# A change to a kernel

A Trainium2 kernel in raw Bass. Each change is traced through the code before it is run; then its result is given, and at the end why.

## The inputs

From the reference program:

~~~python
kernel_name = 'mk_cond_seq_d2_seqx_r2_4d7d4a'
~~~

The reference program's inputs, by name, type and shape:

~~~text
x: float32 [8, 1024, 512]
cond_2048: float32 [8, 1024]
itok_S_0_1023: int32 [1024]
mask_BxSx1_fk1: float32 [8, 1024, 1]
L0_cond_ln_w: float32 [512]
L0_cond_ln_b: float32 [512]
L0_cond_Wq: float32 [512, 512]
L0_cond_bq: float32 [512]
L0_cond_Wk: float32 [512, 512]
L0_cond_bk: float32 [512]
L0_cond_Wv: float32 [512, 512]
L0_cond_bv: float32 [512]
L0_cond_W_emb: float32 [1024, 1024]
L0_cond_b_emb: float32 [1024]
L0_cond_ln2_w: float32 [512]
L0_cond_ln2_b: float32 [512]
L0_cond_W_out: float32 [512, 512]
L0_cond_b_out: float32 [512]
L1_cond_W_ada: float32 [1024, 1536]
L1_cond_b_ada: float32 [1536]
L1_cond_gamma: float32 [512]
L1_cond_beta: float32 [512]
L1_cond_W_in: float32 [512, 2048]
L1_cond_conv_w: float32 [1024, 1, 4]
L1_cond_conv_b: float32 [1024]
L1_cond_W_xp: float32 [1024, 96]
L1_cond_W_dt: float32 [64, 1024]
L1_cond_b_dt: float32 [1024]
L1_cond_A_log: float32 [1024, 16]
L1_cond_D_param: float32 [1024]
L1_cond_W_out: float32 [1024, 512]
~~~

## The kernel

This version passes the check below. Parts that the changes do not touch are left out, as marked.

~~~python
from contextlib import ExitStack
import concourse.bass as bass
from concourse import mybir
F32 = mybir.dt.float32
I32 = mybir.dt.int32
ALU = mybir.AluOpType
ACT = mybir.ActivationFunctionType
AX = mybir.AxisListType
P = 128
BATCH, SEQ, DIM = 8, 1024, 512
HEADS = 8
HEAD = DIM // HEADS
EMB = 1024
INNER, STATE, RANK, TAPS = 1024, 16, 64, 4
# ... lines 15 to 17 left out
KI = INNER // P
KE = EMB // P
NT = SEQ // P
CHUNK = 512
CT = CHUNK // P
CHUNKS = SEQ // CHUNK
XD = RANK + 2 * STATE
DMA = 16
VECTORS = [("L0_cond_ln_w", KD), ("L0_cond_ln_b", KD), ("L0_cond_bk", KD), ("L0_cond_ln2_w", KD), ("L0_cond_ln2_b", KD),
           ("L0_cond_b_emb", 2 * KD), ("L1_cond_b_ada", 2 * KD), ("L1_cond_gamma", KD), ("L1_cond_beta", KD),
           ("L1_cond_conv_b", KI), ("L1_cond_b_dt", KI), ("L1_cond_D_param", KI)]
COLUMN = {name: sum(n for _, n in VECTORS[:i]) for i, (name, _) in enumerate(VECTORS)}
VROWS = sum(n for _, n in VECTORS)
# ... lines 31 to 35 left out
TR_USES = 4 * NT
TR = {"z": 0, "y": 8, "q": 16, "k": 24}
TR_LAST = {"y": 0}
MM_RING, TR_RING = 4, 2
RING = 4
# ... lines 41 to 46 stand in the diff
        for _ in range(n):
            i = seen.get(stage, 0)
            uses[stage, i], seen[stage] = len(uses), i + 1
    return uses
FRONT = work_order(("h", KD), ("xm", KI), ("xd", 1), ("C", 1), ("dt", KI))
PREPARE = (("h", KD), ("xm", KI), ("z", 1), ("xd", 1), ("z", 2), ("C", 1), ("dt", 4), ("z", 2), ("dt", 4), ("z", 3))
# ... lines 53 to 56 left out
CHUNK_ORDER = work_order(("h", KD), ("xm", KI), ("xd", 1), ("C", 1), ("dt", KI), ("init", KI), ("z", KI), ("y", KI))
# ... lines 58 to 65 left out
def need(eng, semaphore, value):
    if not (isinstance(value, int) and value <= 0):
        eng.wait_ge(semaphore, value)
# ... lines 69 to 78 left out
def cond_mamba_kernel(nc, a):
# ... lines 80 to 85 left out
    g.b_dram = scratch("b_rows", [BATCH * CHUNKS, STATE, CHUNK])
    with ExitStack() as whole:
        def sb(name, shape, dt=F32):
            return whole.enter_context(nc.sbuf_tensor(name, shape, dt))
        g.banks = [whole.enter_context(nc.psum_tensor(f"bank{i}", [P, 512], F32)) for i in range(8)]
# ... lines 91 to 94 left out
        g.decay = sb("decay", [P, KI, STATE])
        g.taps = sb("taps", [P, KI, TAPS])
# ... lines 97 to 100 left out
        g.rows = sb("rows1", [P, CT, DIM])
# ... lines 102 to 105 left out
        g.rows_loaded, g.stats, g.aggr, g.var_ready, g.rs_ready, g.normed = (
            whole.enter_context(nc.semaphore(n)) for n in ("rows1_loaded", "stats1", "aggr1", "var1_ready", "rs1_ready", "normed1"))
        with ExitStack() as weights:
            def sl(name, shape):
                return weights.enter_context(nc.sbuf_tensor(name, shape, F32))
            g.w_qkv = {"q": g.rows, "k": sl("w_k", [P, KD, DIM]), "v": sl("w_v", [P, KD, DIM])}
# ... lines 112 to 126 left out
def column(g, name, k):
    return g.cols[:, COLUMN[name] + k:COLUMN[name] + k + 1]
def moments(nc, src, raw, mv, var, stats, aggr, var_ready, n, apart):
    for t in range(NT):
        nc.vector.bn_stats(raw[:, t, :], src[:, t, :]).then_inc(stats, 1)
    need(nc.vector, stats, NT * n + NT)
    nc.vector.sem_inc(apart, 1)
# ... lines 134 to 136 left out
    nc.vector.tensor_scalar(var[:, :], mv[:, :, 1], EPS, None, ALU.add).then_inc(var_ready, 1)
def normed(nc, src, mv, rs, ready):
    for t in range(NT):
        nc.vector.tensor_scalar(src[:, t, :], src[:, t, :], mv[:, t, 0:1], rs[:, t:t + 1], ALU.subtract, ALU.mult).then_inc(ready, 1)
def vector_wide(g, name, n):
    return g.cols[:, COLUMN[name]:COLUMN[name] + n].unsqueeze(2).to_broadcast([P, n, BATCH])
def rows_product(nc, g, bank, w):
    for k in range(KE):
        last = nc.tensor.matmul(g.banks[bank][0:BATCH, :], g.cond_t[:, k, :], w[:, k, :], start=(k == 0), stop=(k == KE - 1))
    return last
def rows_turned(nc, g, bank, rows):
    for m in range(2 * KD):
        last = nc.tensor.transpose(g.banks[bank][:, m * BATCH:(m + 1) * BATCH], rows[:, m * P:(m + 1) * P], g.ident[0:BATCH, 0:BATCH])
# ... lines 150 to 153 left out
def modulation(nc, g, out, rows, scale, shift, w, b, done, n):
    out = out.rearrange("p b i -> p i b")
    nc.vector.scalar_tensor_tensor(out[:, 0:KD, :], rows[:, scale:scale + KD, :], 1.0, vector_wide(g, w, KD), ALU.add, ALU.mult).then_inc(done, 1)
    nc.vector.scalar_tensor_tensor(out[:, KD:2 * KD, :], rows[:, scale:scale + KD, :], 1.0, vector_wide(g, b, KD), ALU.add, ALU.mult).then_inc(done, 1)
    nc.vector.wait_ge(done, n + 2)
    nc.vector.tensor_tensor(out[:, KD:2 * KD, :], out[:, KD:2 * KD, :], rows[:, shift:shift + KD, :], ALU.add).then_inc(done, 1)
def gather_rows(nc, g, x1, c):
    for t in range(CT):
        nc.gpsimd.indirect_dma_start(g.rows[:, t, :], None, x1, bass.IndirectOffsetOnAxis(g.idx_in[:, c * CT + t:c * CT + t + 1], axis=0)).then_inc(g.rows_loaded, DMA)
# ... lines 163 to 165 left out
def rows_moments(nc, g, it, apart):
    need(nc.vector, g.rows_loaded, CT * DMA * (it + 1))
    for t in range(CT):
        nc.vector.bn_stats(g.raw[:, t, :], g.rows[:, t, :]).then_inc(g.stats, 1)
    need(nc.vector, g.stats, CT * it + CT)
    nc.vector.sem_inc(apart, 1)
# ... lines 172 to 174 left out
    nc.vector.tensor_scalar(g.var[:, :], g.mv[:, :, 1], EPS, None, ALU.add).then_inc(g.var_ready, 1)
# ... lines 176 to 179 left out
def prologue(nc, a, g):
    banks, ident, cols = g.banks, g.ident, g.cols
    with ExitStack() as ctx:
        def sb(name, shape, dt=F32):
            return ctx.enter_context(nc.sbuf_tensor(name, shape, dt))
        def sem(name):
            return ctx.enter_context(nc.semaphore(name))
        rows = sb("rows", [VROWS, P])
# ... lines 188 to 216 left out
        block = ctx.enter_context(nc.Block())
        @block.sync
        def _(sp):
            for name, n in VECTORS:
                at = COLUMN[name]
# ... lines 222 to 227 left out
            for half in range(2):
                at = slice(half * DIM, (half + 1) * DIM)
# ... lines 230 to 257 left out
        def _(pe):
# ... lines 259 to 263 left out
            for k in range(KE):
                last = nc.tensor.transpose(banks[2][:, k * BATCH:(k + 1) * BATCH], cond_silu[:, k * P:(k + 1) * P],
# ... lines 266 to 269 left out
            for bank, n in ((3, "q"), (4, "v")):
                for k in range(KD):
                    last = nc.tensor.matmul(banks[bank][:, :], ln_b_wide[:, k, :], g.w_qkv[n][:, k, :], start=(k == 0), stop=(k == KD - 1))
            for i in range(KD):
                for k in range(KD):
                    last = nc.tensor.matmul(banks[5][:, i:i + 1], g.w_qkv["k"][:, k, i * P:(i + 1) * P], column(g, "L0_cond_ln_b", k),
# ... lines 276 to 284 left out
        def _(dve):
# ... lines 286 to 302 left out
            for n in "qkv":
                for k in range(KD):
                    last = nc.vector.tensor_scalar(g.w_qkv[n][:, k, :], g.w_qkv[n][:, k, :], column(g, "L0_cond_ln_w", k), None, ALU.mult)
# ... lines 306 to 316 left out
def layer0(nc, a, g):
    banks, ident = g.banks, g.ident
# ... lines 319 to 321 left out
    with ExitStack() as ctx:
        def sb(name, shape):
            return ctx.enter_context(nc.sbuf_tensor(name, shape, F32))
        def sem(name):
            return ctx.enter_context(nc.semaphore(name))
# ... lines 327 to 367 left out
        block = ctx.enter_context(nc.Block())
# ... lines 369 to 422 left out
        def _(pe):
            def product(use, stationary, moving, blocks):
                n, at = use
                need(pe, mm_empty, n + at - (MM_RING - 1))
                out = banks[at % MM_RING]
                for k in range(blocks):
                    last = nc.tensor.matmul(out[:, :], stationary(k), moving(k), start=(k == 0), stop=(k == blocks - 1))
                last.then_inc(mm_ready, 1)
            def turn(n, at, sources):
                need(pe, tr_empty, n + at - (TR_RING - 1))
                out = banks[MM_RING + at % TR_RING]
                for j, source in enumerate(sources):
                    last = nc.tensor.transpose(out[:, j * P:(j + 1) * P], source, ident[:, :])
                last.then_inc(tr_ready, 1)
            def body(b, prev, cur, more):
                if prev:
# ... lines 439 to 441 left out
                    for t in range(NT):
                        need(pe, mm_empty, n + t - (MM_RING - 1))
                        for i in range(KD):
                            last = nc.tensor.matmul(banks[t % MM_RING][:, i * P:(i + 1) * P], q_t[:, i, t * P:(t + 1) * P], g.att[:, i, :],
# ... lines 446 to 487 left out
                if cur:
# ... lines 489 to 499 left out
                    for i in range(KD):
                        for t in range(NT):
                            last = nc.tensor.matmul(banks[6][:, i * P:(i + 1) * P], k_exp[:, t, i * P:(i + 1) * P], values[:, t, i * P:(i + 1) * P],
# ... lines 503 to 506 left out
        def _(act):
            def bank(at):
                return banks[MM_RING + at % TR_RING]
            def body(b, prev, cur, more):
# ... lines 511 to 524 left out
                if prev:
                    need(act, mod_ready, b)
                    n = tr_use(b, "y")
                    for half in range(2):
                        for i in range(KD):
                            need(act, tr_ready, n + 4 * half + i + 1)
                            nc.scalar.activation(h_t[:, i, half * 512:(half + 1) * 512], bank(i)[:, :], ACT.Silu, scale=mod_cur[:, i:i + 1],
                                                 bias=mod_cur[:, KD + i:KD + i + 1]).then_inc(tr_empty, 1)
# ... lines 533 to 548 left out
        def _(pool):
            def body(b, prev, cur, more):
# ... lines 551 to 554 left out
                if prev:
# ... lines 556 to 558 left out
                    for t in range(NT):
                        nc.gpsimd.tensor_tensor(res[:, t, :], res[:, t, :], g.out_bias[:, :], ALU.add).then_inc(res_ready, 1)
# ... lines 561 to 565 left out
                if cur:
                    for t in range(NT):
                        need(pool, q_top_ready, NT * b + t + 1)
                        heads = qy[:, t, :].rearrange("p (h d) -> p h d", h=HEADS)
                        nc.gpsimd.tensor_tensor(heads, heads, q_top[:, t, :].unsqueeze(2).to_broadcast([P, HEADS, HEAD]), ALU.add).then_inc(q_shifted, 1)
            iterations(pool, body)
        @block.vector
        def _(dve):
            def body(b, prev, cur, more):
# ... lines 575 to 583 left out
                if prev:
                    n = mm_use(b, "y")
                    need(dve, q_inv_ready, b)
                    for t in range(NT):
                        need(dve, mm_ready, n + t + 1)
                        nc.vector.tensor_tensor(qy[:, t, :].rearrange("p (h d) -> p h d", h=HEADS),
                                                banks[t % MM_RING][:, :].rearrange("p (h d) -> p h d", h=HEADS),
                                                q_inv[:, t, :].unsqueeze(2).to_broadcast([P, HEADS, HEAD]), ALU.mult).then_inc(mm_empty, 1)
                    need(dve, mm_empty, n + NT)
                    moments(nc, qy, y_raw, y_mv, y_var, y_stats, y_aggr, y_var_ready, b - 1, started)
                if cur:
                    need(dve, mask_loaded, DMA * (b + 1))
                    nc.vector.tensor_scalar(mask_add[:, :], mask_add[:, :], 1.0, MASKED, ALU.subtract, ALU.mult).then_inc(mask_ready, 1)
                    need(dve, mask_ready, b + 1)
                    n = mm_use(b, "K")
                    for i in range(KD):
                        for half in range(2):
                            need(dve, mm_ready, n + 2 * i + half + 1)
                            nc.vector.scalar_tensor_tensor(k_t[:, i, half * 512:(half + 1) * 512], banks[(2 * i + half) % MM_RING][:, :], g.k_bias[:, i:i + 1],
                                                           mask_add[:, half * 512:(half + 1) * 512], ALU.add, ALU.add).then_inc(mm_empty, 1)
# ... lines 604 to 608 left out
                if not cur:
# ... lines 610 to 616 left out
                    nc.vector.tensor_tensor(gate, banks[6][0:BATCH, :], gate_bias, ALU.add).then_inc(ada_folded, 1)
                    dve.wait_ge(ada_folded, 5)
                    rows_normed(nc, g, 0)
                if cur:
                    n = mm_use(b, "V")
                    for t in range(NT):
                        need(dve, mm_ready, n + t + 1)
                        nc.vector.tensor_tensor(values[:, t, :], banks[t % MM_RING][:, :], g.v_bias[:, :], ALU.add).then_inc(mm_empty, 1)
                if more:
                    need(dve, x_loaded, DMA * (b + 1))
                    moments(nc, z, x_raw, x_mv, x_var, x_stats, x_aggr, x_var_ready, b, started)
                if cur:
                    n = mm_use(b, "Q")
                    for t in range(NT):
                        need(dve, mm_ready, n + t + 1)
                        nc.vector.tensor_tensor(qy[:, t, :], banks[t % MM_RING][:, :], g.q_bias[:, :], ALU.add).then_inc(mm_empty, 1)
# ... lines 633 to 637 left out
                if more:
                    need(dve, x_rs_ready, b + 1)
                    normed(nc, z, x_mv, x_rs, z_ready)
                if prev:
                    n = mm_use(b, "W")
                    for t in range(NT):
                        need(dve, mm_ready, n + t + 1)
                        need(dve, res_ready, NT * (b - 1) + t + 1)
                        nc.vector.tensor_tensor(res[:, t, :], banks[t % MM_RING][:, :], res[:, t, :], ALU.add).then_inc(mm_empty, 1)
                if cur:
                    for t in range(NT):
                        need(dve, q_exp_ready, NT * b + t + 1)
                        nc.vector.tensor_reduce(q_sum[:, t, :], qy[:, t, :].rearrange("p (h d) -> p h d", h=HEADS), AX.X, ALU.add).then_inc(q_summed, 1)
# ... lines 651 to 654 left out
                    for h in range(2):
                        at = slice(h * HEAD, (h + 1) * HEAD)
                        nc.vector.tensor_tensor(g.att[at, :, at], banks[6][at, :].rearrange("p (i d) -> p i d", i=KD)[:, :, at],
                                                k_inv[at, :].unsqueeze(2).to_broadcast([HEAD, KD, HEAD]), ALU.mult).then_inc(att_ready, 1)
            nc.vector.memset(k_sum[:, :], 0.0).then_inc(started, 1)
            iterations(dve, body)
def layer1(nc, a, g):
    banks, ident = g.banks, g.ident
# ... lines 663 to 666 left out
    with ExitStack() as ctx:
        def sb(name, shape):
            return ctx.enter_context(nc.sbuf_tensor(name, shape, F32))
        def sem(name):
            return ctx.enter_context(nc.semaphore(name))
# ... lines 672 to 676 left out
        h_t = sb("h1_t", [P, 2, KD, CHUNK])
        xd = sb("xd", [XD, CHUNK])
        xm = sb("xm", [P, KI, CHUNK])
        zs = sb("zs", [P, KI, CHUNK])
        dt = sb("dt", [P, 2, KI, CHUNK])
        u = sb("u", [P, KI, CHUNK])
        acc = sb("acc", [P, CT, INNER])
        hs = sb("hs", [P, RING, 4, CHUNK])
        b_wide = sb("b_wide", [P, 2, CHUNK])
        c_t = sb("c_t", [P, 2, CT, STATE])
        gate = sb("gate_wide", [P, DIM])
        fin = sb("fin", [P, 2, DIM])
# ... lines 689 to 695 stand in the diff
        w_in_loaded = [sem(f"w_in_loaded{i}") for i in range(W_IN_RING)]
        gate_loaded, b_stored = sem("gate_loaded"), sem("b_stored")
        b_loaded, y_stored = ([sem(f"{n}{i}") for i in range(2)] for n in ("b_loaded", "y_stored"))
        fin_loaded, fin_added, fin_stored = ([sem(f"fin_{n}{i}") for i in range(2)] for n in ("loaded", "added", "stored"))
# ... lines 700 to 710 stand in the diff
                eng.sem_inc(passed, 1)
        def work_bank(place, stage, i):
            return work_banks[place[1][stage, i] % 2]
        def claimed(pe, place, stage, i):
            n = place[1][stage, i]
            need(pe, work_empty[n % 2], place[0] + n // 2)
            return work_banks[n % 2]
        def filled_by(place, stage, i):
            n = place[1][stage, i]
            return work_ready[n % 2], place[0] + n // 2 + 1
# ... lines 721 to 728 left out
        def empties(place, stage, i):
            return work_empty[place[1][stage, i] % 2]
        def either(eng, first_chunk, both_chunks):
            largest = eng.value_load(g.idx_max[0:1, 0:1], min_val=0, max_val=SEQ - 1)
            with eng.If(largest < CHUNK):
# ... lines 734 to 740 left out
        def turns(eng, turn, end):
            turn(0, 0, False, True)
            with eng.Fori(0, BATCH // 2 - 1) as pair:
                turn(2 * pair + 1, 1, True, True)
                turn(2 * pair + 2, 0, True, True)
# ... lines 746 to 751 left out
        def w_in_uses(b, stage):
            n = KI // W_IN_RING
            if stage == "xm":
                return 0 if isinstance(b, int) and b == 0 else n + 2 * n * (b - 1)
            return 2 * n * b + (n if isinstance(b, int) and b == BATCH - 1 else 2 * n)
        @block.sync
        def _(sp):
# ... lines 759 to 763 left out
            def load_w_in(m, stage, before):
                if before is not None:
                    need(sp, *before)
                at = m if stage == "xm" else KI + m
                sp.dma_start(w_in[:, m % W_IN_RING, :, :], w_in_dram[:, :, at * P:(at + 1) * P]).then_inc(w_in_loaded[m % W_IN_RING], DMA)
            def store_b(it, place):
                apart(sp, *read_by(place, "xd", 0))
                sp.dma_start(g.b_dram[bass.ds(it, 1)].rearrange("o s t -> (o s) t"), xd[RANK:RANK + STATE, :]).then_inc(b_stored, DMA)
            def load_b(it, s):
                apart(sp, b_stored, DMA * (it + 1))
                apart(sp, inputs_ready, HALVES * it + 2 * (s - 1))
# ... lines 775 to 780 left out
            def load_fin(b, k, stores):
                if k < 2:
                    apart(sp, y_stored[k % 2], DMA * CT // 2 * stores)
# ... lines 784 to 802 left out
            def turn(b, par, prev, more):
                place = turn_place(b)
                for s in range(STATE):
# ... lines 806 to 830 left out
                    if s == 2 and not more:
                        sp.wait_ge(*filled_by(place, "init", KI - 1))
                        sp.dma_start(xm[:, :, :], batch_tiles(x1_rows, b)).then_inc(last_loaded, DMA)
# ... lines 834 to 840 left out
            def first_chunk():
# ... lines 842 to 849 left out
                def end():
                    for t in range(CT):
                        store_y(BATCH - 1, 0, t)
                    for i in range(2):
                        sp.wait_ge(last_added[i], DMA * NT // 2)
                        half = slice(i * NT // 2, (i + 1) * NT // 2)
                        sp.dma_start(batch_tiles(out_rows, BATCH - 1)[:, half, :], xm[:, half, :]).then_inc(last_stored, DMA)
# ... lines 857 to 880 left out
        def _(pe):
            pe.wait_ge(d_ready, KI)
            def norm_turned(it, place, i):
                need(pe, g.normed, CT * it + CT)
                out = claimed(pe, place, "h", i)
                for t in range(CT):
                    last = nc.tensor.transpose(out[:, t * P:(t + 1) * P], g.rows[:, t, i * P:(i + 1) * P], ident[:, :])
                last.then_inc(fills(place, "h", i), 1)
            def project_in(par, place, loads, stage, m, ks, norm_place):
# ... lines 890 to 895 left out
                for k in ks:
                    last = nc.tensor.matmul(work_bank(place, stage, m)[:, :], w_in[:, m % W_IN_RING, k, :], h_t[:, par, k, :],
                                            start=(k == 0), stop=(k == KD - 1))
                if ks[-1] == KD - 1:
                    last.then_inc(fills(place, stage, m), 1)
            def project_xd(it, place, js):
# ... lines 902 to 904 left out
                for j in js:
                    need(pe, xm_ready, KI // 2 * it + j // 2 + 1)
                    last = nc.tensor.matmul(work_bank(place, "xd", 0)[0:XD, :], w_xp[:, j, :], xm[:, j, :], start=(j == 0), stop=(j == KI - 1))
                if js[-1] == KI - 1:
                    last.then_inc(fills(place, "xd", 0), 1)
            def c_turned(place):
                out = claimed(pe, place, "C", 0)
                need(pe, *read_by(place, "xd", 0))
                for t in range(CT):
                    last = nc.tensor.transpose(out[:, t * XD:(t + 1) * XD], xd[:, t * P:(t + 1) * P], ident[0:XD, 0:XD])
                last.then_inc(fills(place, "C", 0), 1)
# ... lines 916 to 918 left out
            def x_turned(place, j):
                out = claimed(pe, place, "init", j)
                for t in range(CT):
                    last = nc.tensor.matmul(out[:, t * P:(t + 1) * P], xm[:, j, t * P:(t + 1) * P], d_diag[:, j, :], start=True, stop=True)
                last.then_inc(fills(place, "init", j), 1)
            def states_turned(it, q, t):
                n = CT * q + t
                if t == 0:
                    need(pe, scanned, BLOCKS * it + 4 * (q + 1))
                need(pe, summed, CT * HALVES * it + max(n - len(state_banks) + 1, 0))
                for j in range(4):
                    last = nc.tensor.transpose(state_banks[n % len(state_banks)][:, j * P:(j + 1) * P], hs[:, q % RING, j, t * P:(t + 1) * P], ident[:, :])
                last.then_inc(turned, 1)
            def y_turned(it, place, j):
                need(pe, summed, CT * HALVES * it + CT * HALVES)
                out = claimed(pe, place, "y", j)
                for t in range(CT):
                    last = nc.tensor.transpose(out[:, t * P:(t + 1) * P], acc[:, t, j * P:(j + 1) * P], ident[:, :])
                last.then_inc(fills(place, "y", j), 1)
            def project_out(it, place, t, js):
                if js[0] == 0:
                    need(pe, out_empty, CT * it + t)
                    if t == 0:
                        pe.wait_ge(w_y_loaded, DMA)
                        for j in (KI - 2, KI - 1):
                            apart(pe, *read_by(place, "y", j))
                for j in js:
                    last = nc.tensor.matmul(out_bank[:, :], zs[:, j, t * P:(t + 1) * P], w_y[:, j, :], start=(j == 0), stop=(j == KI - 1))
                if js[-1] == KI - 1:
                    last.then_inc(out_ready, 1)
            def turn(b, par, prev, more):
# ... lines 950 to 956 left out
                for q in range(HALVES):
                    for t in range(CT):
# ... lines 959 to 962 left out
                        if prev:
                            for tile, first in enumerate((4, 22, 32, 43)):
                                if first <= n < first + KI:
                                    project_out(b - 1, place, tile, [n - first])
                        if more:
                            if 12 <= n < 12 + KD:
                                norm_turned(b + 1, place, n - 12)
                            if 17 <= n < 17 + KI * KD:
                                project_in(1 - par, place, w_in_uses(b + 1, "xm"), "xm", (n - 17) // KD, [(n - 17) % KD], place)
                            if 53 <= n < 53 + KI:
# ... lines 973 to 979 stand in the diff
                            if first <= n < first + KD:
                                project_in(par, place, w_in_uses(b, "z"), "z", m, [n - first], None)
            def front(it, par, place, loads):
                for i in range(KD):
                    norm_turned(it, place, i)
                for m in range(KI):
                    project_in(par, place, loads, "xm", m, range(KD), place)
# ... lines 987 to 1017 left out
        @block.scalar
        def _(act):
            def filled(place, stage, i):
                need(act, *filled_by(place, stage, i))
                return work_bank(place, stage, i)
            def norm_modulated(it, par, place, i):
                need(act, mod_ready, it + 1)
# ... lines 1025 to 1030 stand in the diff
                part = xm[:, 2 * pair:2 * pair + 2, :]
                nc.scalar.activation(part, part, ACT.Silu).then_inc(xm_ready, 1)
            def keep_z(place, m):
                src = filled(place, "z", m)
                nc.scalar.copy(zs[:, m, :], src[:, :]).then_inc(empties(place, "z", m), 1)
            def silu_z(place, half):
                for m in (4 * half + 2, 4 * half + 3):
                    need(act, *read_by(place, "z", m))
                part = zs[:, 4 * half:4 * half + 4, :]
                nc.scalar.activation(part, part, ACT.Silu).then_inc(zs_ready, 1)
            def keep_xd(it, place):
                need(act, b_stored, DMA * it)
                src = filled(place, "xd", 0)
                nc.scalar.copy(xd[:, :], src[0:XD, :]).then_inc(empties(place, "xd", 0), 1)
            def keep_c(par, place):
                src = filled(place, "C", 0)
                nc.scalar.copy(c_t[:, par, :, :], src[:, 0:CT * XD].rearrange("p (t x) -> p t x", x=XD)[:, :, RANK + STATE:]).then_inc(empties(place, "C", 0), 1)
            def split_dt(it, par, place, j):
                if j == 4:
                    need(act, dt_ready, 2 * it + 1)
                src = filled(place, "dt", j)
                nc.scalar.activation(g.rows[:, j % 4, :], src[:, :], ACT.Relu, bias=column(g, "L1_cond_b_dt", j))
                nc.scalar.activation(dt[:, par, j, :], src[:, :], ACT.Abs, bias=column(g, "L1_cond_b_dt", j)).then_inc(empties(place, "dt", j), 1)
            def exp_dt(par, place, half):
                for j in (4 * half + 2, 4 * half + 3):
                    need(act, *read_by(place, "dt", j))
                part = dt[:, par, 4 * half:4 * half + 4, :]
                nc.scalar.activation(part, part, ACT.Exp, scale=-1.0).then_inc(dt_exp, 1)
            def log_dt(it, par, half):
                need(act, dt_exp, 2 * it + half + 1)
                part = dt[:, par, 4 * half:4 * half + 4, :]
                nc.scalar.activation(part, part, ACT.Ln, bias=1.0).then_inc(dt_log, 1)
            def start_sum(place, j):
                src = filled(place, "init", j)
                nc.scalar.copy(acc[:, :, j * P:(j + 1) * P], src[:, :].rearrange("p (t d) -> p t d", t=CT)).then_inc(empties(place, "init", j), 1)
            def decays(it, par, k):
# ... lines 1067 to 1082 stand in the diff
                        if 17 <= n < 17 + KD:
                            norm_modulated(b + 1, 1 - par, place, n - 17)
                        if n in (33, 41, 49, 57):
                            silu_x(place, (n - 33) // 8)
                        if n == 65:
# ... lines 1088 to 1109 stand in the diff
                for half in range(2):
                    for j in range(4 * half, 4 * half + 4):
                        split_dt(it, par, place, j)
                    exp_dt(par, place, half)
                    log_dt(it, par, half)
# ... lines 1115 to 1117 left out
            def both_chunks():
                def body(b):
                    for c in range(CHUNKS):
# ... lines 1121 to 1125 left out
                        for k in range(BLOCKS):
                            decays(it, c, k)
                        for m in range(KI):
                            keep_z(place, m)
                        silu_z(place, 0)
                        silu_z(place, 1)
                batches(act, body)
            either(act, first_chunk, both_chunks)
        @block.gpsimd
        def _(pool):
            def gather(it, b, c):
                need(pool, dt_ready, 2 * it)
                apart(pool, idx_in_ready, b)
                gather_rows(nc, g, g.x1_dram, c)
            def add_dt(it, par, half):
                need(pool, dt_log, 2 * it + half + 1)
                part = dt[:, par, 4 * half:4 * half + 4, :]
                nc.gpsimd.tensor_tensor(part, part, g.rows[:, :, :], ALU.add).then_inc(dt_ready, 1)
            def dt_x(it, par, half):
                need(pool, dt_ready, 2 * it + half + 1)
                need(pool, xm_ready, KI // 2 * it + 2 * half + 2)
                need(pool, inputs_ready, HALVES * it - 2 + half + 1)
                part = slice(4 * half, 4 * half + 4)
                nc.gpsimd.tensor_tensor(u[:, part, :], dt[:, par, part, :], xm[:, part, :], ALU.mult).then_inc(u_ready, 1)
            def inputs(it, q):
                s, half = q // 2, q % 2
# ... lines 1152 to 1156 left out
                nc.gpsimd.tensor_tensor(hs[:, q % RING, :, :], u[:, 4 * half:4 * half + 4, :], b_wide[:, s % 2, :].unsqueeze(1).to_broadcast([P, 4, CHUNK]),
                                        ALU.mult).then_inc(inputs_ready, 1)
            def y_complete(stores):
                for i in range(2):
                    apart(pool, y_stored[i], DMA * CT // 2 * stores)
            def add_y(b, k, reach):
                apart(pool, fin_loaded[k % 2], DMA * (NT // 2 * b + k // 2 + 1))
                nc.gpsimd.indirect_dma_start(fin[:, k % 2, :], None, g.y_dram[0:reach, :], bass.IndirectOffsetOnAxis(g.idx_first[:, k:k + 1], axis=0),
                                             compute_op=ALU.add).then_inc(fin_added[k % 2], DMA)
            def turn(b, par, prev, more):
                for q in range(HALVES):
                    inputs(b, q)
                    if more and q >= HALVES - 2:
                        dt_x(b + 1, 1 - par, q - (HALVES - 2))
                    if more:
                        if q == 1:
                            gather(b + 1, b + 1, 0)
                        if q == 4:
                            rows_rsqrt(nc, g, b + 1)
                        if q == 24:
                            add_dt(b + 1, 1 - par, 0)
                        if q == 29:
                            add_dt(b + 1, 1 - par, 1)
                    if prev and 20 <= q < 20 + NT:
                        if q == 20:
                            y_complete(b)
                        add_y(b - 1, q - 20, CHUNK)
            def finish(b, stores, reach):
                y_complete(stores)
                for k in range(NT):
                    add_y(b, k, reach)
            def first_chunk():
                def end():
                    y_complete(BATCH)
                    pool.wait_ge(last_loaded, DMA)
                    for k in range(NT):
                        nc.gpsimd.indirect_dma_start(xm[:, k, :], None, g.y_dram[0:CHUNK, :], bass.IndirectOffsetOnAxis(g.idx_first[:, k:k + 1], axis=0),
                                                     compute_op=ALU.add).then_inc(last_added[k // (NT // 2)], DMA)
# ... lines 1195 to 1206 left out
            either(pool, first_chunk, both_chunks)
        @block.vector
        def _(dve):
            def modulate(b):
                dve.sem_inc(passed, 1)
# ... lines 1212 to 1236 stand in the diff
            def scan(it, k):
                need(dve, da_ready, BLOCKS * it + k + 1)
# ... lines 1239 to 1245 stand in the diff
                    need(dve, da_ready, BLOCKS * it + k + 1)
# ... lines 1247 to 1253 stand in the diff
                        nc.vector.tensor_copy(carry[:, j, s:s + 1], out[:, CHUNK - 1:CHUNK]).then_inc(carried, 1)
            def add_states(it, par, place, q, t):
                s, jg = q // 2, q % 2
                if q < 2:
                    for j in (4 * jg + 2, 4 * jg + 3):
# ... lines 1259 to 1262 left out
                part = acc[:, t, jg * 512:(jg + 1) * 512]
                nc.vector.scalar_tensor_tensor(part, state_banks[(CT * q + t) % len(state_banks)][:, :], c_t[:, par, t, s:s + 1], part, ALU.mult, ALU.add).then_inc(summed, 1)
            def gate_y(it, place, j):
                need(dve, zs_ready, 2 * it + j // 4 + 1)
                need(dve, *filled_by(place, "y", j))
                nc.vector.tensor_tensor(zs[:, j, :], work_bank(place, "y", j)[:, :], zs[:, j, :], ALU.mult).then_inc(empties(place, "y", j), 1)
            def gate_out(it, t, finals):
# ... lines 1270 to 1275 left out
                nc.vector.tensor_tensor(fin[:, t % 2, :], out_bank[:, :], gate[:, :], ALU.mult).then_inc(out_empty, 1)
            def next_rows():
                nc.vector.tensor_scalar(g.idx_in[:, :], g.idx_in[:, :], SEQ, None, ALU.add).then_inc(idx_in_ready, 1)
            def turn(b, par, prev, more):
                place = turn_place(b)
                for q in range(HALVES):
                    for t in range(CT):
                        n = CT * q + t
                        scan(b, n)
                        if q:
                            add_states(b, par, place, q - 1, t)
                        if prev:
                            if q < 2:
                                gate_y(b - 1, place, 4 * q + t)
                            for tile, at in enumerate((17, 35, 45, 56)):
# ... lines 1291 to 1297 stand in the diff
                            rows_moments(nc, g, b + 1, passed)
                        if q == 3:
                            rows_normed(nc, g, b + 1)
                        if q == 4:
                            next_rows()
                for t in range(CT):
                    add_states(b, par, place, HALVES - 1, t)
            def first_chunk():
# ... lines 1306 to 1312 stand in the diff
                def end():
                    for j in range(KI):
                        gate_y(BATCH - 1, end_place, j)
                    for t in range(CT):
                        gate_out(BATCH - 1, t, BATCH)
                turns(dve, turn, end)
            def both_chunks():
                def body(b):
                    for c in range(CHUNKS):
                        it = CHUNKS * b + c
                        place = chunk_place(it)
                        halos = KI * (1 + TAPS - 1) * b
                        modulate(b)
                        if not (isinstance(it, int) and it == 0):
# ... lines 1327 to 1336 stand in the diff
                                tap(it, place, m, back)
                        for half in range(2):
                            finish_dt(it, c, half)
                        for q in range(HALVES):
                            scan_on(it, b, c, q)
# ... lines 1342 to 1349 left out
            for j in range(KI):
                nc.vector.tensor_scalar(d_diag[:, j, :], ident[:, :], column(g, "L1_cond_D_param", j), None, ALU.mult).then_inc(d_ready, 1)
# ... lines 1352 to 1369 left out
~~~

## The check

Each version is built for the chip and then run in the instruction-level simulator with its race detector on. The run must end, and the outputs must be finite and agree with the reference within bounds. A version can fail by a data race, a semaphore race, a deadlock, NaN or inf, wrong values, a read of memory that it has not written, or a refusal by the build. The simulator fills memory that was never written with NaN and refuses most reads of bytes that still belong to an earlier tile.

## Change 1, to the kernel above

~~~diff
--- before.py
+++ after.py
@@ -41,6 +41,8 @@
 BLOCKS = STATE * KI
 HALVES = BLOCKS // 4
 W_IN_RING = 4
+FOUR_BANKS = 60
+assert FOUR_BANKS % 3 == 0 and (BLOCKS - FOUR_BANKS) % 4 == 0
 def work_order(*stages):
     uses, seen = {}, {}
     for stage, n in stages:
@@ -689,7 +691,7 @@
         mod_cur = sb("mod1_cur", [P, 2 * KD])
         halo = sb("halo", [P, KI, TAPS - 1])
         carry = sb("carry", [P, KI, STATE])
-        state_banks, out_bank, decay_banks, work_banks = banks[0:2], banks[2], banks[3:6], banks[6:8]
+        state_banks, out_bank, work_banks = banks[0:2], banks[2], banks[6:8]
         weights_loaded, w_y_loaded, d_ready = sem("weights1_loaded"), sem("w_y_loaded"), sem("d_ready")
         last_loaded, last_stored = sem("last_loaded"), sem("last_stored")
         last_added = [sem(f"last_added{i}") for i in range(2)]
@@ -700,11 +702,13 @@
         fin_free, idx_in_ready, mod_ready = (sem(n) for n in ("fin_free", "idx_in_ready", "mod1_ready"))
         work_ready, work_empty = ([sem(f"work_{n}{i}") for i in range(2)] for n in ("ready", "empty"))
         out_ready, out_empty = sem("out_ready"), sem("out_empty")
-        tap_done, halo_done = sem("tap_done"), sem("halo_done")
+        first_tapped, tap_done, halo_done = sem("first_tapped"), sem("tap_done"), sem("halo_done")
         xm_ready, zs_ready, dt_exp, dt_log, dt_ready, u_ready = (sem(n) for n in ("xm_ready", "zs_ready", "dt_exp", "dt_log", "dt_ready", "u_ready"))
         da_ready, inputs_ready, scanned, turned, summed, carried = (sem(n) for n in ("da_ready", "inputs_ready", "scanned", "turned1", "summed", "carried"))
         passed = sem("passed1")
         block = ctx.enter_context(nc.Block())
+        def decay_bank(k):
+            return banks[3 + k % 3] if k < FOUR_BANKS else banks[2 + (k - FOUR_BANKS) % 4]
         def apart(eng, semaphore, value):
             need(eng, semaphore, value)
             if not isinstance(value, int):
@@ -973,7 +977,7 @@
                                 project_xd(b + 1, place, [n - 53])
                             if n == 69:
                                 c_turned(place)
-                            for j, at in enumerate((70, 72, 73, 75, 92, 93, 95, 97)):
+                            for j, at in enumerate((70, 72, 73, 75, 90, 91, 93, 95)):
                                 if n == at:
                                     project_dt(place, j)
                         for m, first in enumerate((49, 61, 65, 76, 80, 98, 102, 106)):
@@ -1025,6 +1029,10 @@
                 src = filled(place, "h", i)
                 nc.scalar.activation(h_t[:, par, i, :], src[:, :], ACT.Identity, scale=mod_cur[:, i:i + 1],
                                      bias=mod_cur[:, KD + i:KD + i + 1]).then_inc(empties(place, "h", i), 1)
+            def first_tap(place, m):
+                src = filled(place, "xm", m)
+                nc.scalar.activation(xm[:, m, :], src[:, :], ACT.Identity, scale=g.taps[:, m, TAPS - 1:TAPS],
+                                     bias=column(g, "L1_cond_conv_b", m)).then_inc(first_tapped, 1)
             def silu_x(place, pair):
                 for m in (2 * pair, 2 * pair + 1):
                     need(act, *read_by(place, "xm", m))
@@ -1067,16 +1075,19 @@
                 s, j = k // KI, k % KI
                 if k < KI:
                     need(act, dt_ready, 2 * it + j // 4 + 1)
-                need(act, scanned, BLOCKS * it + (k - len(decay_banks) + 1 if k >= 2 else k - 1))
-                nc.scalar.activation(decay_banks[k % len(decay_banks)][:, :], dt[:, par, j, :], ACT.Exp, scale=g.decay[:, j, s:s + 1]).then_inc(da_ready, 1)
+                need(act, scanned, BLOCKS * it + (k - 2 if k <= FOUR_BANKS else k - 3))
+                nc.scalar.activation(decay_bank(k)[:, :], dt[:, par, j, :], ACT.Exp, scale=g.decay[:, j, s:s + 1]).then_inc(da_ready, 1)
             def turn(b, par, prev, more):
                 place = turn_place(b)
-                ahead = len(decay_banks)
-                for k in range(ahead):
+                for k in range(3):
                     decays(b, par, k)
                 for n in range(BLOCKS):
-                    if n + ahead < BLOCKS:
-                        decays(b, par, n + ahead)
+                    if more and 25 <= n < 25 + KI * TAPS and (n - 25) % TAPS == 0:
+                        first_tap(place, (n - 25) // TAPS)
+                    if n + 3 <= FOUR_BANKS:
+                        decays(b, par, n + 3)
+                    if FOUR_BANKS < n + 4 < BLOCKS:
+                        decays(b, par, n + 4)
                     if n < KI:
                         start_sum(place, n)
                     if more:
@@ -1088,22 +1099,24 @@
                             keep_xd(b + 1, place)
                         if n == 74:
                             keep_c(1 - par, place)
-                        for j, at in enumerate((75, 77, 79, 81, 97, 99, 101, 103)):
+                        for j, at in enumerate((75, 77, 79, 81, 95, 97, 99, 101)):
                             if n == at:
                                 split_dt(b + 1, 1 - par, place, j)
-                        if n in (83, 105):
-                            exp_dt(1 - par, place, n // 105)
-                        if n in (86, 108):
-                            log_dt(b + 1, 1 - par, n // 108)
+                        if n in (83, 103):
+                            exp_dt(1 - par, place, n // 103)
+                        if n in (86, 106):
+                            log_dt(b + 1, 1 - par, n // 106)
                     for m, at in enumerate((58, 69, 73, 90, 91, 106, 110, 114)):
                         if n == at:
                             keep_z(place, m)
-                    if n in (92, 116):
-                        silu_z(place, n // 116)
+                    if n in (92, 121):
+                        silu_z(place, n // 121)
             def front(it, par, place):
                 for i in range(KD):
                     norm_modulated(it, par, place, i)
                 for pair in range(KI // 2):
+                    first_tap(place, 2 * pair)
+                    first_tap(place, 2 * pair + 1)
                     silu_x(place, pair)
                 keep_xd(it, place)
                 keep_c(par, place)
@@ -1212,25 +1225,27 @@
                 nc.vector.tensor_copy(mod_cur[:, :], g.mod_l1[:, bass.ds(b, 1), :].rearrange("p o i -> p (o i)")).then_inc(mod_ready, 1)
             def tap(it, place, m, back):
                 bank, w = work_bank(place, "xm", m), g.taps[:, m, TAPS - 1 - back:TAPS - back]
-                if back == 0:
-                    need(dve, *filled_by(place, "xm", m))
-                    nc.vector.tensor_scalar(xm[:, m, :], bank[:, :], w, column(g, "L1_cond_conv_b", m), ALU.mult, ALU.add).then_inc(tap_done, 1)
+                if back == 1:
+                    need(dve, first_tapped, KI * it + m + 1)
                 else:
-                    need(dve, tap_done, (TAPS - 1) * (KI * it + m) + back)
-                    last = back == TAPS - 1
-                    nc.vector.scalar_tensor_tensor(xm[:, m, back:], bank[:, 0:CHUNK - back], w, xm[:, m, back:], ALU.mult,
-                                                   ALU.add).then_inc(empties(place, "xm", m) if last else tap_done, 1)
+                    need(dve, tap_done, (TAPS - 2) * (KI * it + m) + back - 1)
+                last = back == TAPS - 1
+                nc.vector.scalar_tensor_tensor(xm[:, m, back:], bank[:, 0:CHUNK - back], w, xm[:, m, back:], ALU.mult,
+                                               ALU.add).then_inc(empties(place, "xm", m) if last else tap_done, 1)
             def halo_taps(it, m, done):
-                need(dve, tap_done, (TAPS - 1) * (KI * it + m) + 1)
+                need(dve, first_tapped, KI * it + m + 1)
                 for back in range(1, TAPS):
                     need(dve, halo_done, done + back - 1)
                     nc.vector.scalar_tensor_tensor(xm[:, m, 0:back], halo[:, m, TAPS - 1 - back:], g.taps[:, m, TAPS - 1 - back:TAPS - back],
                                                    xm[:, m, 0:back], ALU.mult, ALU.add).then_inc(halo_done, 1)
                 need(dve, halo_done, done + TAPS - 1)
-            def finish_dt(it, par, half):
+            def add_dt(it, par, half):
                 part = slice(4 * half, 4 * half + 4)
                 need(dve, dt_log, 2 * it + half + 1)
                 nc.vector.tensor_tensor(dt[:, par, part, :], dt[:, par, part, :], g.rows[:, :, :], ALU.add).then_inc(dt_ready, 1)
+            def finish_dt(it, par, half):
+                part = slice(4 * half, 4 * half + 4)
+                add_dt(it, par, half)
                 need(dve, dt_ready, 2 * it + half + 1)
                 need(dve, xm_ready, KI // 2 * it + 2 * half + 2)
                 nc.vector.tensor_tensor(u[:, part, :], dt[:, par, part, :], xm[:, part, :], ALU.mult).then_inc(u_ready, 1)
@@ -1239,7 +1254,7 @@
                 if k % 4 == 0:
                     need(dve, inputs_ready, HALVES * it + k // 4 + 1)
                 block = hs[:, k // 4 % RING, k % 4, :]
-                nc.vector.tensor_tensor_scan(block, decay_banks[k % len(decay_banks)][:, :], block, 0.0, ALU.mult, ALU.add).then_inc(scanned, 1)
+                nc.vector.tensor_tensor_scan(block, decay_bank(k)[:, :], block, 0.0, ALU.mult, ALU.add).then_inc(scanned, 1)
             def scan_on(it, b, c, q):
                 for k in range(4 * q, 4 * q + 4):
                     s, j = k // KI, k % KI
@@ -1247,7 +1262,7 @@
                     need(dve, inputs_ready, HALVES * it + q + 1)
                     need(dve, carried, BLOCKS * (b + c))
                     out = hs[:, q % RING, k % 4, :]
-                    nc.vector.tensor_tensor_scan(out, decay_banks[k % len(decay_banks)][:, :], out, carry[:, j, s:s + 1] if c else 0.0,
+                    nc.vector.tensor_tensor_scan(out, decay_bank(k)[:, :], out, carry[:, j, s:s + 1] if c else 0.0,
                                                  ALU.mult, ALU.add).then_inc(scanned, 1)
                     if c == 0:
                         need(dve, scanned, BLOCKS * it + k + 1)
@@ -1291,7 +1306,8 @@
                                 if n == at:
                                     gate_out(b - 1, tile, b)
                         if more and 25 <= n < 25 + KI * TAPS:
-                            tap(b + 1, place, (n - 25) // TAPS, (n - 25) % TAPS)
+                            for back in ((), (1,), (2, 3), ())[(n - 25) % TAPS]:
+                                tap(b + 1, place, (n - 25) // TAPS, back)
                     if more:
                         if q == 2:
                             modulate(b + 1)
@@ -1306,7 +1322,7 @@
                 modulate(0)
                 next_rows()
                 for m in range(KI):
-                    for back in range(TAPS):
+                    for back in range(1, TAPS):
                         tap(0, front_place, m, back)
                 for half in range(2):
                     finish_dt(0, 0, half)
@@ -1327,10 +1343,10 @@
                             rows_moments(nc, g, it, passed)
                             rows_normed(nc, g, it)
                         for m in range(KI):
-                            tap(it, place, m, 0)
                             if c:
                                 halo_taps(it, m, halos + KI + (TAPS - 1) * m)
                             else:
+                                apart(dve, first_tapped, KI * it + m + 1)
                                 need(dve, halo_done, halos)
                                 nc.vector.tensor_copy(halo[:, m, :], work_bank(place, "xm", m)[:, CHUNK - TAPS + 1:]).then_inc(halo_done, 1)
                             for back in range(1, TAPS):
~~~

### Trace

1. The hunks, in order.
 - Constants: `FOUR_BANKS = 60`, with an assert (60 % 3 = 0, 68 % 4 = 0).
 - `decay_banks` is removed. `decay_bank(k)` gives banks 3..5 for k < 60 and banks 2..5 after that. Bank 2 is also `out_bank`.
 - A new semaphore `first_tapped`.
 - PE: `project_dt` 4..7 moves to n = 90, 91, 93, 95.
 - ACT: new `first_tap` (work bank to `xm`); new `scanned` thresholds; a new decay issue loop; split, exp, log and `silu_z` are moved.
 - `front` gains `first_tap` calls.
 - DVE: tap 0 is gone, the `tap_done` base is 2 per block, and `halo_taps` waits on `first_tapped`. `finish_dt` is split in two, the scans use `decay_bank`, and taps 1 and (2,3) fall in slots 1 and 2.
 - `both_chunks` gets an `apart` wait before the halo copy.

2. Is every decay issued once? The prelude gives k = 0..2. `n + 3 <= 60` gives k = 3..60 for n = 0..57. `60 < n + 4 < 128` gives k = 61..127 for n = 57..123. At n = 57 both fire, in the order 60, 61. There is no gap and no repeat.

3. Does each decay wait for the reader of its bank?
 - k = 3..59: the last user is k-3, which needs `scanned` k-2; the code gives k-2.
 - k = 61: bank 3, last user 57, needs 58 = k-3. k = 62: bank 4, user 58, needs 59. k = 63: bank 5, user 59, needs 60. k = 64: bank 2, user 60, needs 61. From there the period is four and k-3 is exact.
 - Next turn: 125, 126, 127 lie in banks 3, 4, 5. k = 0 takes bank 3 and needs 126, which is 128-2. k = 1 needs 127. k = 2 needs 128. `k - 2` gives exactly these.

4. Can ACT's k = 60 write bank 2 under `project_out` or `gate_out`? Output tile 3 takes matmuls at PE n = 43..50, and DVE runs `gate_out` at n = 56. k = 60 waits for `scanned` 58, which is scan 57, issued after that `gate_out`. VectorE is strict FIFO by the Trainium skill's PSUM page, and `gate_out` itself waits for PE's product. Precedent on another engine: the Relu into `g.rows` has no increment and is covered by later ACT increments. With no `prev`, nothing in the turn uses bank 2 before.

5. Does PE write bank 2 in the next turn while scan 124 reads it? `project_out` for tile 0 waits `read_by(place, "y", j)` for j = 6, 7. Those gates need `y_turned`, which waits `summed` for all 128 products. Each product needs a transpose, and the last group waits `scanned` 128*(it+1). ACT's last write is before that scan. Closed, and the same chain serves the end and both chunks.

6. `first_tap` operands: Identity from PSUM with per-partition scale and bias, the form `norm_modulated` uses. The scale `taps[:, m, 3:4]` and bias `L1_cond_conv_b` match the removed tap 0. The writer of `g.taps` is in left-out lines; the tensor belongs to the whole kernel like `g.decay`, which ACT already reads.

7. Can ACT overwrite `xm` still in use? In a turn, the readers of batch b are PE `x_turned` and `project_xd` and Pool `dt_x` (for batch 0, DVE `finish_dt` in its place). `filled` for xm comes from later PE matmuls. At n = 25 ACT has seen `scanned` 25; those scans waited on `inputs_ready`, and those inputs follow both `dt_x` calls (for batch 0, both `finish_dt` calls). In both chunks the reader `finish_dt` is on DVE ahead of the scans that ACT's decays awaited. The last turn's DMA into `xm` happens only with `not more`, where no `first_tap` is issued.

8. Tap counts. Taps 1 and 2 raise `tap_done`, two per block; tap 3 raises `empties`. Tap 2 waits 2B+1, tap 3 waits 2B+2, with B = KI*it+m. Tap 1 waits `first_tapped` B+1. ACT raises that 8 times per iteration in `front` and in the turn (n = 25, 29, .., 53). The both-chunks ACT call to `front` is in left-out lines. `silu_x` at 33 reads blocks 0 and 1; tap 3 of block 1 is at DVE n = 31, and `read_by` holds it.

9. Halo path. In chunk 0 the copy from the work bank now waits on `first_tapped`, which implies PE's fill and the end of ACT's read of that bank. In chunk 1, `halo_taps` waits on it, then `halo_done`; tap 1 follows the last `halo_done` wait. PE cannot refill until tap 3, later on DVE.

10. Does `first_tap` make a cycle? For m = 0, PE fills at n = 20, needing `scanned` 24 and `summed` about 19 (DVE step 22). ACT at n = 25 has issued decays through 27 before it blocks. DVE first waits on `first_tapped` at n = 26. For m = 7, PE fills at 48, needing scan 51; ACT stands at 53 with decay 55 issued. PE's claim for m needs tap 3 of m-2, at DVE 19+4m, which needs `first_tap` m-2 at ACT 17+4m. No cycle.

11. The moved dt work. PE order remains z3, z4, dt4..7, z5..7, as `PREPARE` has it.
 - dt4 at PE 90 needs z3 emptied at ACT 90, which needs scan 90 and sums through about 85. PE has done those.
 - dt5 at 91 needs z4 at ACT 91. dt6 at 93 needs split 4 at ACT 95: scan 95, sum 90, transpose 90 done.
 - dt7 at 95 needs split 5 at ACT 97: scan 97, sum 92. z5 at 98 needs split 6 at ACT 99.
 - Split 4 waits Pool `add_dt` half 0, after `inputs(24)`, whose ring slot needs transposes through 83. The sync engine's weight loads are partly left out, so their margin is not shown; no printed wait needs a later PE step.

12. Divisions: 83//103 = 0 and 103//103 = 1; 86//106 = 0 and 106//106 = 1; 92//121 = 0 and 121//121 = 1. `silu_z` half 1 at 121 follows `keep_z` 6 and 7 at 110 and 114 and precedes the next turn's gates. The `add_dt` split on DVE keeps all three waits and the order.

13. Weighing. No printed line yields a fault. The riskiest new access is decay 60 into `out_bank`, closed by `scanned` 58 behind the `gate_out` at n = 56; in the other direction it is closed by `summed` in `y_turned`. What remains is the unseen writer of `g.taps` and the sync schedule. The forecast is that the version passes.

Verdict before the run: it passes the check (chance of passing: 86 in 100).

### Result

The version passed the check.

## Why change 1 passed

A near version failed with a semaphore race:

~~~text
SemaphoreRace: Activation (I-14038) increments semaphore 206:tap_done from 3 to 4 and is not ordered after DVE (I-19908)'s wait for it >= 2, which can be met by DVE (I-19906) (incremented it to 2) and also by this update: on hardware the wait may pass after either.
~~~

From that version to this one (the hunks that bear on the fault; 11 others are left out):

~~~diff
--- before.py
+++ after.py
@@ -701,9 +703,11 @@
         work_ready, work_empty = ([sem(f"work_{n}{i}") for i in range(2)] for n in ("ready", "empty"))
         out_ready, out_empty = sem("out_ready"), sem("out_empty")
-        tap_done, halo_done = sem("tap_done"), sem("halo_done")
+        first_tapped, tap_done, halo_done = sem("first_tapped"), sem("tap_done"), sem("halo_done")
         xm_ready, zs_ready, dt_exp, dt_log, dt_ready, u_ready = (sem(n) for n in ("xm_ready", "zs_ready", "dt_exp", "dt_log", "dt_ready", "u_ready"))
         da_ready, inputs_ready, scanned, turned, summed, carried = (sem(n) for n in ("da_ready", "inputs_ready", "scanned", "turned1", "summed", "carried"))
         passed = sem("passed1")
         block = ctx.enter_context(nc.Block())
+        def decay_bank(k):
+            return banks[3 + k % 3] if k < FOUR_BANKS else banks[2 + (k - FOUR_BANKS) % 4]
         def apart(eng, semaphore, value):
             need(eng, semaphore, value)
@@ -1029,5 +1033,5 @@
                 src = filled(place, "xm", m)
                 nc.scalar.activation(xm[:, m, :], src[:, :], ACT.Identity, scale=g.taps[:, m, TAPS - 1:TAPS],
-                                     bias=column(g, "L1_cond_conv_b", m)).then_inc(tap_done, 1)
+                                     bias=column(g, "L1_cond_conv_b", m)).then_inc(first_tapped, 1)
             def silu_x(place, pair):
                 for m in (2 * pair, 2 * pair + 1):
@@ -1213,10 +1226,13 @@
             def tap(it, place, m, back):
                 bank, w = work_bank(place, "xm", m), g.taps[:, m, TAPS - 1 - back:TAPS - back]
-                need(dve, tap_done, (TAPS - 1) * (KI * it + m) + back)
+                if back == 1:
+                    need(dve, first_tapped, KI * it + m + 1)
+                else:
+                    need(dve, tap_done, (TAPS - 2) * (KI * it + m) + back - 1)
                 last = back == TAPS - 1
                 nc.vector.scalar_tensor_tensor(xm[:, m, back:], bank[:, 0:CHUNK - back], w, xm[:, m, back:], ALU.mult,
                                                ALU.add).then_inc(empties(place, "xm", m) if last else tap_done, 1)
             def halo_taps(it, m, done):
-                need(dve, tap_done, (TAPS - 1) * (KI * it + m) + 1)
+                need(dve, first_tapped, KI * it + m + 1)
                 for back in range(1, TAPS):
                     need(dve, halo_done, done + back - 1)
@@ -1332,5 +1347,5 @@
                                 halo_taps(it, m, halos + KI + (TAPS - 1) * m)
                             else:
-                                apart(dve, *filled_by(place, "xm", m))
+                                apart(dve, first_tapped, KI * it + m + 1)
                                 need(dve, halo_done, halos)
                                 nc.vector.tensor_copy(halo[:, m, :], work_bank(place, "xm", m)[:, CHUNK - TAPS + 1:]).then_inc(halo_done, 1)
~~~

The easiest place to break is the hand-off of the taps. `first_tap` now runs on ACT while taps 1 to 3 stay on DVE, and in `front` ACT is held back from DVE's chain of taps only through the bank claims and the waits of `silu_x` after each pair of blocks (in a turn its decays also wait on `scanned`). In `front` it can therefore finish block m+1's first tap while DVE is still in block m, for even m (the two blocks of one pair).

The near version let `first_tap` end in `.then_inc(tap_done, 1)`. The message gives the increments to 2 and from 3 to 4; with the printed code the order in block 0 is: first tap to 1, tap 1 to 2, tap 2 to 3, then ACT's next increment, 3 to 4, likely block 1's first tap. DVE's wait for tap 2 was `(TAPS - 1) * (KI * it + m) + back`, which is 2. The message says that this wait can be met by DVE's increment or by ACT's. Tap 2 could then start before tap 1 had updated `xm`.

Here ACT increments only `first_tapped`, and tap 1 waits `KI * it + m + 1`. `tap_done` is raised by DVE alone, two per block, with waits 2B+1 and 2B+2 where B = `KI * it + m`. Each wait has one source of increments. A second source would also be safe if each of its increments that a wait does not count were ordered after that wait or after the increments that the wait counts; in the near version ACT's was ordered after neither.

In chunk 0 of the both-chunks path, `apart(dve, first_tapped, KI * it + m + 1)` also holds DVE's halo copy until ACT has read the bank. The PSUM page counts two engines reading one bank and quadrant at once as a collision.

The trace in hindsight. The forecast was right. Step 8 carried the deciding facts: ACT raises `first_tapped`, while taps 1 and 2 raise `tap_done` "two per block", with waits 2B+1 and 2B+2. It never asked whether a second engine could meet those waits, and step 13 named decay 60 as the riskiest access instead.

Recounted: decay 60 waits for 58, `project_out` tile 3 ends at 50, `gate_out` stands at 56, and xm block 7 is filled at 48.

Steps 6, 8 and 11 leaned on left-out lines: the writer of `g.taps`, ACT's call of `front` in both chunks, and the sync loads. The pass settles those for the simulator only on the path that the inputs take through `either`; a chip run is not run.

To carry over. When one step of a counted chain moves to another engine, check for each wait on the chain's semaphore whether the moved engine can run ahead and meet it. Give that engine's increments their own semaphore if it can.
